# A change to a kernel

A Trainium2 kernel in Tile for eight cores. Each change is traced through the code before it is run; then its result is given, and at the end why.

## The inputs

From the reference program:

~~~python
kernel_name = 'mk_macaron_d2_jaxref_r8_421d48'
~~~

The reference program's inputs, by name, type and shape, before any split over the cores:

~~~text
L0_attn_hidden_states: bfloat16 [4, 512, 256]
L0_attn_q_w: bfloat16 [256, 256]
L0_attn_q_b: bfloat16 [256]
L0_attn_k_w: bfloat16 [256, 256]
L0_attn_k_b: bfloat16 [256]
L0_attn_v_w: bfloat16 [256, 256]
L0_attn_v_b: bfloat16 [256]
L0_attn_o_w: bfloat16 [256, 256]
L0_attn_o_b: bfloat16 [256]
L0_ffn_router_w: bfloat16 [32, 256]
L0_ffn_gate_w: bfloat16 [32, 96, 256]
L0_ffn_up_w: bfloat16 [32, 96, 256]
L0_ffn_down_w: bfloat16 [32, 256, 96]
L1_attn_D_param: bfloat16 [256]
L1_attn_log_dt: bfloat16 [256]
L1_attn_A_real_log: bfloat16 [256, 8]
L1_attn_A_imag: bfloat16 [256, 8]
L1_attn_C_re: bfloat16 [256, 8]
L1_attn_C_im: bfloat16 [256, 8]
L1_ffn_gate_w: bfloat16 [8, 256]
L1_ffn_shared_wg: bfloat16 [352, 256]
L1_ffn_shared_wu: bfloat16 [352, 256]
L1_ffn_shared_wd: bfloat16 [256, 352]
L1_ffn_exp_wg: bfloat16 [8, 176, 256]
L1_ffn_exp_wu: bfloat16 [8, 176, 256]
L1_ffn_exp_wd: bfloat16 [8, 256, 176]
~~~

## The kernel

This version passes the check below. Parts that the changes do not touch are left out, as marked.

~~~python
import numpy as np
import ml_dtypes
from concourse import mybir
from concourse.masks import make_identity
AX = ("core_a", "core_b", "hbm")
BF = mybir.dt.bfloat16
HF = mybir.dt.float16
F32 = mybir.dt.float32
ACT = mybir.ActivationFunctionType
OP = mybir.AluOpType
GROUPS = [list(range(8))]
def input_shard_spec():
    return {
        "L0_attn_hidden_states": (None, AX, None),
        "L0_attn_q_w": (AX, None),
        "L0_attn_k_w": (AX, None),
        "L0_attn_v_w": (AX, None),
        "L0_attn_o_w": (AX, None),
        "L0_ffn_gate_w": (AX, None, None),
        "L0_ffn_up_w": (AX, None, None),
        "L0_ffn_down_w": (AX, None, None),
        "L1_ffn_shared_wg": (AX, None),
# ... lines 23 to 28 left out
def kernel(tc, ins, outs):
    from contextlib import ExitStack
    with ExitStack() as es:
        build(tc, ins, outs, es)
class Op:
    def __init__(self, eng, cost, fn, lat, table, takes, bias):
        self.eng, self.cost, self.fn, self.lat = eng, cost, fn, lat
        self.table, self.takes, self.bias = table, takes, bias
        self.deps, self.users = [], []
        self.path = 0.0
        self.locks = None
        self.end = None
class Slots:
    def __init__(self, n):
        self.free = [0.0] * n
class Plan:
    LAT = {"PE": 0.2, "ACT": 0.19, "DVE": 0.13, "POOL": 0.1, "DQ": 0.35, "SP": 0.0, "IN": 0.0}
    def __init__(self):
        self.ops = []
        self.writers, self.readers = {}, {}
        self.slot_users = {}
        self.bias = 0.0
    def op(self, eng, cost, fn=None, r=(), w=(), table=None, takes=None, after=(), lat=None, bias=None):
        o = Op(eng, cost, fn, self.LAT[eng] if lat is None else lat, table, takes, self.bias if bias is None else bias)
        deps = set(after)
        for k in r:
            deps.update(self.writers.get(k, ()))
        for k in w:
            deps.update(self.writers.get(k, ()))
            deps.update(self.readers.get(k, ()))
        for k in r:
            self.readers.setdefault(k, []).append(o)
        for k in w:
            self.writers[k] = [o]
            self.readers[k] = []
        for k in (*r, *w):
            if k in self.slot_users:
                self.slot_users[k].append(o)
        if takes is not None:
            self.slot_users[takes[1]] = [o]
        o.deps = list(deps)
        for d in deps:
            d.users.append(o)
        self.ops.append(o)
        return o
    def schedule(self):
# ... lines 75 to 78 left out
        left = {o: len(o.deps) for o in self.ops}
# ... lines 80 to 82 left out
        held = {k: list(v) for k, v in self.slot_users.items()}
        holder = {}
        order = []
        while avail:
# ... lines 87 to 123 left out
            if o.takes is not None:
                slots, key = o.takes
                i = slots.free.index(min(slots.free))
                slots.free[i] = float("inf")
                holder[key] = (slots, i)
            for key in list(holder):
                h = held[key]
                if o in h:
                    h.remove(o)
                    if not h:
                        slots, i = holder.pop(key)
                        slots.free[i] = max(u.end + u.lat for u in self.slot_users[key])
            order.append(o)
            for u in o.users:
                left[u] -= 1
                if not left[u]:
                    avail.append(u)
        assert len(order) == len(self.ops)
        order.sort(key=lambda o: o.start)
        return order
class Buf:
    def __init__(self, make):
        self.make, self.tile = (make, None) if callable(make) else (None, make)
    def __getitem__(self, i):
        if self.tile is None:
            self.tile = self.make()
        return self.tile[i]
def build(tc, ins, outs, es):
    nc = tc.nc
    V, S, P, T, SY = nc.vector, nc.scalar, nc.gpsimd, nc.tensor, nc.sync
    es.enter_context(tc.manual_schedule())
    const = es.enter_context(tc.sbuf_pool(name="const", bufs=1))
    work = es.enter_context(tc.sbuf_pool(name="work", bufs=6))
    pg_pool = es.enter_context(tc.psum_pool(name="pg", bufs=2))
    pu_pool = es.enter_context(tc.psum_pool(name="pu", bufs=2))
    py_pool = es.enter_context(tc.psum_pool(name="py", bufs=2))
    pm_pool = es.enter_context(tc.psum_pool(name="pm", bufs=2))
    slots = {"pg": Slots(2), "pu": Slots(2), "py": Slots(2), "pm": Slots(2), "sg": Slots(6), "h1": Slots(6), "h": Slots(6)}
    pools = {"pg": pg_pool, "pu": pu_pool, "py": py_pool, "pm": pm_pool, "sg": work, "h1": work, "h": work}
    plan = Plan()
    plan.bias = 5000.0
    op = plan.op
    uid = [0]
    def st(shape, dt, name=None):
        uid[0] += 1
        return Buf(const.tile(list(shape), dt, name=f"{name or 't'}_{uid[0]}"))
    def rot(kind, shape, dt):
        b = Buf(lambda: pools[kind].tile(list(shape), dt, name=kind))
        return b, (slots[kind], b)
    gn = st([128, 3, 256], BF, "gn")
    un = st([128, 3, 256], BF, "un")
    xin = st([128, 2, 256], BF, "xin")
    dn = st([128, 2, 4, 96], BF, "dn")
    rn = st([40, 256], BF, "rn")
    sel = st([128, 8, 128], HF, "sel")
    an = st([128, 256], BF, "an")
    bias = st([128, 4, 256], BF, "bias")
# ... lines 181 to 195 left out
    S.dma_start(out=un[:], in_=usr)
    SY.dma_start(out=xin[:], in_=ins["L0_attn_hidden_states"][:, :, :].flatten_outer_dims().rearrange("(s p) h -> p s h", s=2))
    SY.dma_start(out=rn[0:32, :], in_=ins["L0_ffn_router_w"][:, :])
    SY.dma_start(out=rn[32:40, :], in_=ins["L1_ffn_gate_w"][:, :])
    SY.dma_start(out=dn[:, 0], in_=ins["L0_ffn_down_w"][:, 0:128, :].rearrange("e h i -> h e i"))
    SY.dma_start(out=dn[:, 1], in_=ins["L0_ffn_down_w"][:, 128:256, :].rearrange("e h i -> h e i"))
    idb_t = st([128, 128], BF, "idb")
    make_identity(nc, idb_t[:])
    idb = idb_t[:]
    idh = st([128, 128], HF, "idh")
    V.tensor_copy(out=idh[:], in_=idb)
    warm = st([128, 1], F32, "warm")
    V.memset(warm[:], 0.0)
    S.activation(out=warm[:], in_=warm[:], func=ACT.Silu)
    V.memset(sel[:].rearrange("p r c -> p (r c)"), 0.0)
    SY.dma_start(out=sel[0:32].rearrange("p r c -> p (r c)"), in_=sel_d[:, :])
    negh = st([128, 1], F32, "negh")
    P.memset(negh[:], -0.5)
    wpad = []
    for s in range(2):
        wq = st([128, 128], HF, "wpad")
        P.memset(wq[:], 0.0)
        wpad.append(wq)
    onesrow = st([128, 128], BF, "onesrow")
    P.memset(onesrow[:], 0.0)
    P.memset(onesrow[0:1, :], 1.0)
    P.memset(bias[:], 0.0)
    vxs, bds = [], []
    for s in range(2):
        vx = st([128, 8, 34], BF, "vx")
        P.memset(vx[:, :, 32:34], 1.0)
        vxs.append(vx)
        bd = st([128, 4, 4, 34], BF, "bd")
        V.memset(bd[:].rearrange("p a g c -> p (a g c)"), 0.0)
        bds.append(bd)
    convb = st([128, 2, 448], HF, "convb")
    P.memset(convb[:, :, 0:192], 0.0)
    for j, nm in enumerate(("q", "k", "v", "o")):
        SY.dma_start(out=an[32 * j:32 * j + 32, :], in_=ins[f"L0_attn_{nm}_w"][:, :])
# ... lines 235 to 246 left out
    for j, nm in enumerate(("A_real_log", "A_imag", "C_re", "C_im")):
        SY.dma_start(out=sm[:, j], in_=ins[f"L1_attn_{nm}"][:, :].rearrange("(k p) n -> p k n", p=128))
    for i, (key, at) in enumerate((("gn", 11.6), ("x", 12.1), ("rn", 12.6), ("dn", 13.4), ("sel", 14.6), ("an", 18.0),
                                   ("bias", 21.5), ("cst", 22.5), ("gn1", 27.0), ("dn1", 29.0), ("sm", 33.0))):
        plan.writers[key] = [op("IN", 0.0, lat=at, bias=1000.0 - i)]
    qw = st([128, 2, 256], BF, "qw")
    g1p = st([128, 2, 2, 14, 128], BF, "g1p")
    gu_all = [st([128, 8, 2, 2, 128], BF, "gu_all") for b in range(3)]
    d_all = [st([128, 8, 256], BF, "d_all") for b in range(3)]
    a_all = st([128, 8, 2, 128], BF, "a_all")
    g1_all = st([128, 8, 2, 2, 220], BF, "g1_all")
    d1_all = st([128, 13, 256], BF, "d1_all")
    d1_last = st([96, 256], BF, "d1_last")
# ... lines 260 to 272 left out
    last_dq = []
    def send(key, src_keys, full, out, src, us, pat="R p f -> S p R f", in_order=True, part=None):
        sem = sems.pop(0)
        def go():
            inc = cc.remote_dma_broadcast_einops(out, src() if callable(src) else src, remote_sem=sem, repeat=pat)
            cc.wait_inc(sem, inc, acquire=[full[:] if part is None else part])
        t = op("POOL", 0.06, go, r=src_keys, lat=0.45, after=[last_send[0]] if in_order and last_send[0] else [])
        last_send[0] = t
        q = op("DQ", us, None, w=[key], after=[t, *last_dq])
        last_dq[:] = [q]
        return q
    def transpose_send(kind, key, parts, width, eng, dst, dst_key, cost, dt=BF, pes=0.06):
        shape, fill, src_keys = parts
        b, takes = rot(kind, shape, dt)
        op("PE", pes * width, lambda: fill(b), r=src_keys, w=[b], takes=takes)
        f = V.tensor_copy if eng == "DVE" else S.copy
        op(eng, cost, lambda: f(out=dst, in_=b[:]), r=[b], w=[dst_key])
    def fill_gu(c):
        def f(b):
            for j, src in enumerate((gn, un)):
                for k in range(2):
                    T.transpose(b[:][:, j, k, :], src[:, c, 128 * k:128 * k + 128], idb)
        return f
    def fill_d(c):
        def f(b):
            for k in range(2):
                T.transpose(b[:][:, k, :], dn[:, k].rearrange("p e (i b) -> p b (e i)", b=3)[:, c], idb)
        return f
# ... lines 301 to 305 left out
    def fill_r(b):
        for k in range(2):
            T.transpose(b[:][:, k, :], rn[:, 128 * k:128 * k + 128], idb[0:40, 0:40])
    plan.bias = 4000.0
    transpose_send("pm", None, ([128, 2, 40], fill_r, ["rn"]), 2, "DVE", rT[:], "rT", 0.106)
    def fill_a(b):
        for k in range(2):
            T.transpose(b[:][:, k, :], an[:, 128 * k:128 * k + 128], idb)
# ... lines 314 to 316 left out
    plan.bias = 950.0
    def fill_g1(j):
        def f(b):
            for k in range(2):
                T.transpose(b[:][:, k, 0:128], gn1[:, j, 0, 128 * k:128 * k + 128], idb)
                T.transpose(b[:][:, k, 128:220], gn1[0:92, j, 1, 128 * k:128 * k + 128], idb[0:92, 0:92])
        return f
# ... lines 324 to 327 left out
    def fill_d1():
        for k in range(2):
            T.transpose(b_d1[:][:, 0, 128 * k:128 * k + 128], dn1[:, k, 0:128], idb)
            T.transpose(b_d1[:][0:92, 1, 128 * k:128 * k + 128], dn1[:, k, 128:220], idb)
    def copy_d1():
        S.copy(out=d1_t[:, 0, :], in_=b_d1[:][:, 0, :])
        S.copy(out=d1_t[0:92, 1, :], in_=b_d1[:][0:92, 1, :])
    def dma_d1():
        for b in range(14):
            m = 16 if b < 13 else 12
            q = 16 * (b % 8)
            SY.dma_start(out=d1_s[0:m, b, :], in_=d1_t[q:q + m, b // 8, :])
    op("PE", 0.25, fill_d1, r=["dn1"], w=[b_d1], takes=tk)
    op("ACT", 0.53, copy_d1, r=[b_d1], w=["d1_t"])
    op("SP", 7.0, dma_d1, r=["d1_t"], w=["d1_s"], lat=6.0)
    def arrange(j, k, b0, b1):
        def f():
            P.tensor_copy(
                out=g1p[:, j, k, b0:b1, :].rearrange("p b (r c) -> p b r c", r=8),
                in_=g1_all[:, :, j, k, 16 * b0:16 * b1].rearrange("p r (b c) -> p b r c", b=b1 - b0))
        return f
    def arrange_last(j, k):
        def f():
            P.tensor_copy(out=g1p[:, j, k, 13, 0:96].rearrange("p (r c) -> p r c", r=8), in_=g1_all[:, :, j, k, 208:220])
        return f
    def send_d1(after):
        last_send[0] = after
        send("d1", ["d1_s"], d1_all, d1_all[:].rearrange("p b h -> p (b h)"), d1_s[:, 0:13, :].rearrange("p b h -> p (b h)"), 2.367, pat="R p f -> S (R p) f")
        send("d1l", ["d1_s"], d1_last, d1_last[:], d1_s[0:12, 13, :], 0.137, pat="R p f -> S (R p) f")
    def arrange_all(after):
        for b0, b1 in ((11, 13), (0, 4), (4, 8), (8, 11)):
            for j in range(2):
                for k in range(2):
                    op("POOL", 0.06 + 0.125 * (b1 - b0), arrange(j, k, b0, b1), r=["g1"], after=[after], w=[("g1p", j, k, b0)])
                    if b0 == 11:
                        op("POOL", 0.2, arrange_last(j, k), r=["g1"], after=[after], w=[("g1p", j, k, 13)])
    smf, svf = st((128, 4, 2, 8), F32), st((128, 2, 2), F32)
# ... lines 365 to 367 left out
    wr, wi, taps = st((128, 4, 2, 8), F32), st((128, 4, 2, 8), F32), st((128, 4, 2), F32)
    diag = st([128, 4, 2, 128], HF, "diag")
    MAGIC = 12582912.0
    PI = 3.1415925
    dtb = dt_[:].unsqueeze(2).to_broadcast([128, 2, 8])
    def tt(o, a, b, f):
        P.tensor_tensor(out=o, in0=a, in1=b, op=f)
    def ts(o, a, s1, s2, f0, f1):
        P.tensor_scalar(out=o, in0=a, scalar1=s1, scalar2=s2, op0=f0, op1=f1)
    def pool(cost, *fs, r=(), w=(), after=()):
        def go():
            for f in fs:
                f()
        return op("POOL", cost, go, r=["tapq", *r], w=["tapq", *w], after=after)
    op("POOL", 0.35, lambda: (P.tensor_copy(out=smf[:], in_=sm[:]), P.tensor_copy(out=svf[:], in_=sv[:])), r=["sm"], w=["smf"])
    def exps_a():
        S.activation(out=dt_[:], in_=svf[:, 0, :], func=ACT.Exp)
        S.activation(out=ar[:], in_=smf[:, 0], func=ACT.Exp)
    def exps_b():
        S.activation(out=er[:], in_=re[:], func=ACT.Exp, scale=-1.0)
    ai, cr, ci = smf[:, 1], smf[:, 2], smf[:, 3]
    def cmul(orr, oi, a_r, a_i, b_r, b_i):
        pool(0.55, lambda: tt(t1[:], a_r, b_r, OP.mult), lambda: tt(t2[:], a_i, b_i, OP.mult))
        pool(0.55, lambda: tt(orr, t1[:], t2[:], OP.subtract), lambda: tt(t1[:], a_r, b_i, OP.mult))
        pool(0.55, lambda: tt(t2[:], a_i, b_r, OP.mult), lambda: tt(oi, t1[:], t2[:], OP.add))
    def tap_ops(after):
        plan.bias = 0.0
        pool(0.5, lambda: tt(ang[:, 1], smf[:, 1], dtb, OP.mult),
             lambda: ts(ang[:, 0], ang[:, 1], float(np.pi / 2), 0.0, OP.add, OP.add), r=["exps_a"], after=[after])
        pool(0.5, lambda: ts(rnd[:], ang[:], float(1 / (2 * np.pi)), MAGIC, OP.mult, OP.add),
             lambda: ts(rnd[:], rnd[:], -MAGIC, float(-2 * np.pi), OP.add, OP.mult))
        pool(0.6, lambda: tt(ang[:], ang[:], rnd[:], OP.add), lambda: ts(ang[:], ang[:], PI, -PI, OP.min, OP.max))
        op("ACT", 0.12, lambda: S.activation(out=cs[:], in_=ang[:], func=ACT.Sin), r=["tapq"], w=["sin"], table="silu")
        pool(0.5, lambda: tt(z[:], cs[:], er[:].unsqueeze(1).to_broadcast([128, 2, 2, 8]), OP.mult),
             lambda: ts(nr[:], z[:, 0], -1.0, 0.0, OP.add, OP.add), r=["sin", "exps_b"])
        cmul(c1[:], c2[:], cr, ci, nr[:], z[:, 1])
        pool(0.4, lambda: ts(mr[:], ar[:], -1.0, 0.0, OP.mult, OP.add), lambda: ts(mi[:], ai, -1.0, 0.0, OP.mult, OP.add))
        cmul(q1[:], q2[:], c1[:], c2[:], mr[:], mi[:])
        pool(0.6, lambda: tt(t1[:], ar[:], ar[:], OP.mult), lambda: tt(t2[:], ai, ai, OP.mult), lambda: tt(t1[:], t1[:], t2[:], OP.add))
        op("DVE", 0.17, lambda: V.reciprocal(out=inv[:], in_=t1[:]), r=["tapq"], w=["inv"])
        pool(0.4, lambda: tt(wr[:, 0], q1[:], inv[:], OP.mult), lambda: tt(wi[:, 0], q2[:], inv[:], OP.mult), r=["inv"])
        for j in range(3):
            cmul(wr[:, j + 1], wi[:, j + 1], wr[:, j], wi[:, j], z[:, 0], z[:, 1])
        def total():
            V.tensor_reduce(out=taps[:], in_=wr[:], axis=mybir.AxisListType.X, op=OP.add)
            V.tensor_scalar(out=taps[:], in0=taps[:], scalar1=2.0, scalar2=None, op0=OP.mult)
            V.tensor_tensor(out=taps[:, 0, :], in0=taps[:, 0, :], in1=svf[:, 1, :], op=OP.add)
        op("DVE", 0.6, total, r=["tapq"], w=["taps"])
        for j in range(4):
            for k in range(2):
                def mk(j=j, k=k):
                    P.tensor_scalar(out=diag[:, j, k, :], in0=idh[:], scalar1=taps[:, j, k:k + 1], scalar2=0.0, op0=OP.mult, op1=OP.add)
                op("POOL", 0.34, mk, r=["taps"], w=[("diag", j, k)])
        plan.bias = chain_bias(1)
    phase = [0]
    stats = [None, None]
    normed = [None, None]
    def chain_bias(s):
        return 3000.0 - 500.0 * s
    x = [(xin[:, 0, :], "x"), (xin[:, 1, :], "x")]
    def residual(s, b, bkey, scalar, dt=F32):
        xo = st([128, 256], dt, "x")
        xa, xk = x[s]
        if scalar is None:
            f = lambda: V.tensor_tensor(out=xo[:], in0=b[:], in1=xa, op=OP.add)
        else:
            f = lambda: V.scalar_tensor_tensor(out=xo[:], in0=b[:], scalar=scalar, in1=xa, op0=OP.mult, op1=OP.add)
        op("DVE", 0.335, f, r=[bkey, xk], w=[xo])
        x[s] = (xo[:], xo)
    def layernorm_T(s, dst, dst_key, eng="ACT"):
        xa, xk = x[s]
        s6, mv, ve, rs = st([128, 6], F32), st([128, 2], F32), st([128, 1], F32), st([128, 1], F32)
        xn = st([128, 256], HF, "xn")
        op("DVE", 0.335, lambda: V.bn_stats(out=s6[:], in_=xa), r=[xk], w=[s6])
        op("DVE", 0.075, lambda: V.bn_aggr(out=mv[:], in_=s6[:]), r=[s6], w=[mv])
        op("DVE", 0.069, lambda: V.tensor_scalar(out=ve[:], in0=mv[:, 1:2], scalar1=1e-5, scalar2=None, op0=OP.add), r=[mv], w=[ve])
        stats[s] = op("POOL", 0.505, lambda: P.tensor_tensor(out=rs[:], in0=ve[:], in1=negh[:], op=OP.pow), r=[ve], w=[rs])
        normed[s] = op("DVE", 0.323, lambda: V.tensor_scalar(out=xn[:], in0=xa, scalar1=mv[:, 0:1], scalar2=rs[:], op0=OP.subtract, op1=OP.mult), r=[xk, mv, rs], w=[xn])
        b, takes = rot("pm", [128, 2, 128], HF)
        def tr():
            for k in range(2):
                T.transpose(b[:][:, k, :], xn[:, 128 * k:128 * k + 128], idh[:])
        op("PE", 0.13, tr, r=[xn], w=[b], takes=takes)
        if eng == "ACT":
            op("ACT", 0.264, lambda: S.copy(out=dst, in_=b[:]), r=[b], w=[dst_key])
        else:
            op("DVE", 0.2, lambda: V.tensor_copy(out=dst, in_=b[:]), r=[b], w=[dst_key])
    def norm(s, eng="ACT"):
        xT = st([128, 2, 128], HF, "xT")
        layernorm_T(s, xT[:], xT, eng)
        return xT
    def router(xT, n0, n):
        b, takes = rot("pm", [128, n], F32)
        def mm():
            for k in range(2):
                T.matmul(b[:], lhsT=xT[:, k, :], rhs=rT[:, k, n0:n0 + n], start=k == 0, stop=k == 1)
        op("PE", 0.06, mm, r=[xT, "rT"], w=[b], takes=takes)
        return b
    def route0(s, xT):
        pl = router(xT, 0, 32)
        m8, nb, sm_ = st([128, 8], F32), st([128, 1], F32), st([128, 1], F32)
        th, dd, ee, em = (st([128, 32], F32) for _ in range(4))
        op("DVE", 0.1, lambda: V.max(out=m8[:], in_=pl[:]), r=[pl], w=[m8])
        op("DVE", 0.07, lambda: V.tensor_scalar(out=nb[:], in0=m8[:, 0:1], scalar1=-0.5, scalar2=None, op0=OP.mult), r=[m8], w=[nb])
        op("ACT", 0.171, lambda: S.activation(out=th[:], in_=pl[:], func=ACT.Tanh, bias=nb[:], scale=0.5), r=[pl, nb], w=[th])
        op("DVE", 0.085, lambda: V.tensor_scalar(out=dd[:], in0=th[:], scalar1=-1.0, scalar2=1.0, op0=OP.mult, op1=OP.add), r=[th], w=[dd])
        op("DVE", 0.269, lambda: V.reciprocal(out=dd[:], in_=dd[:]), r=[dd], w=[dd])
        op("DVE", 0.102, lambda: V.scalar_tensor_tensor(out=ee[:], in0=th[:], scalar=1.0, in1=dd[:], op0=OP.add, op1=OP.mult), r=[th, dd], w=[ee])
        op("DVE", 0.163, lambda: V.scalar_tensor_tensor(out=em[:], in0=pl[:], scalar=m8[:, 3:4], in1=ee[:], op0=OP.is_ge, op1=OP.mult, accum_out=sm_[:]), r=[pl, m8, ee], w=[em])
        op("DVE", 0.075, lambda: V.reciprocal(out=sm_[:], in_=sm_[:]), r=[em], w=[sm_])
        w = wpad[s]
        op("DVE", 0.146, lambda: V.tensor_scalar(out=w[:, 0:32], in0=em[:], scalar1=sm_[:], scalar2=None, op0=OP.mult), r=[em, sm_], w=[w])
        b, takes = rot("pm", [128, 128], HF)
        wT = st([128, 128], HF, "wT")
        op("PE", 0.06, lambda: T.transpose(b[:], w[:], idh[:]), r=[w], w=[b], takes=takes)
        op("DVE", 0.131, lambda: V.tensor_copy(out=wT[:], in_=b[:]), r=[b], w=[wT])
        wb = st([128, 8, 128], HF, "wb")
        for hf in range(2):
            def half(hf=hf):
                pw, takes = rot("pm", [128, 4, 128], F32)
                def mm():
                    for r in range(4):
                        T.matmul(pw[:][:, r, :], lhsT=sel[:, 4 * hf + r, :], rhs=wT[:], start=True, stop=True)
                op("PE", 0.25, mm, r=[wT, "sel"], w=[pw], takes=takes)
                op("ACT", 0.478, lambda: S.copy(out=wb[:, 4 * hf:4 * hf + 4, :], in_=pw[:]), r=[pw], w=[(wb, hf)])
            half()
        return wb
    def ffn0(s):
        xT = norm(s)
        wb = route0(s, xT)
        py, py_takes = rot("py", [128, 256], F32)
        plan.bias = 1000.0 - 100.0 * phase[0]
        for g in range(6):
            def group(g=g, b=g // 2, hf=g % 2):
                pg, tg = rot("pg", [128, 4, 128], F32)
                pu, tu = rot("pu", [128, 4, 128], F32)
                sg, ts_ = rot("sg", [128, 4, 128], HF)
                h1, t1_ = rot("h1", [128, 4, 128], HF)
                h, th_ = rot("h", [128, 4, 128], HF)
                def mm(pd, j):
                    def f():
                        for r in range(4):
                            for k in range(2):
                                T.matmul(pd[:][:, r, :], lhsT=gu_all[b][:, 4 * hf + r, j, k, :], rhs=xT[:, k, :], start=k == 0, stop=k == 1)
                    return f
                def down():
                    for r in range(4):
                        n = 4 * g + r
                        T.matmul(py[:], lhsT=h[:][:, r, :], rhs=d_all[b][:, 4 * hf + r, :], start=n == 0, stop=n == 23)
                op("PE", 0.53, mm(pg, 0), r=[xT, f"gu{b}"], w=[pg], takes=tg)
                op("ACT", 0.478, lambda: S.activation(out=sg[:], in_=pg[:], func=ACT.Silu), r=[pg], w=[sg], takes=ts_, table="silu")
                op("PE", 0.53, mm(pu, 1), r=[xT, f"gu{b}"], w=[pu], takes=tu)
                op("DVE", 0.602, lambda: V.scalar_tensor_tensor(out=h1[:], in0=sg[:], scalar=1.0 / 128, in1=pu[:], op0=OP.mult, op1=OP.mult), r=[sg, pu], w=[h1], takes=t1_)
                op("DVE", 0.335, lambda: V.tensor_tensor(out=h[:], in0=h1[:], in1=wb[:, 4 * hf:4 * hf + 4, :], op=OP.mult), r=[h1, (wb, hf)], w=[h], takes=th_)
                op("PE", 0.53, down, r=[h, f"d{b}"], w=[py], takes=py_takes if g == 0 else None)
            group()
        plan.bias = chain_bias(s)
        residual(s, py, py, 64.0)
    def ffn1(s, last=False):
        xT = norm(s)
        pl = router(xT, 32, 8)
        m8, sm_, th, em = st([128, 8], F32), st([128, 1], F32), st([128, 8], F32), st([128, 8], F32)
        w = st([128, 8, 16], HF, "w1")
        wb = st([128, 128], HF, "wb1")
        op("DVE", 0.08, lambda: V.max(out=m8[:], in_=pl[:]), r=[pl], w=[m8])
        op("ACT", 0.12, lambda: S.activation(out=th[:], in_=pl[:], func=ACT.Tanh, scale=0.5), r=[pl], w=[th])
        op("DVE", 0.07, lambda: V.tensor_scalar(out=th[:], in0=th[:], scalar1=1.0, scalar2=None, op0=OP.add), r=[th], w=[th])
        op("DVE", 0.14, lambda: V.scalar_tensor_tensor(out=em[:], in0=pl[:], scalar=m8[:, 1:2], in1=th[:], op0=OP.is_ge, op1=OP.mult, accum_out=sm_[:]), r=[pl, m8, th], w=[em])
        op("DVE", 0.07, lambda: V.tensor_scalar(out=sm_[:], in0=sm_[:], scalar1=2e-20, scalar2=None, op0=OP.add), r=[em], w=[sm_])
        op("DVE", 0.075, lambda: V.reciprocal(out=sm_[:], in_=sm_[:]), r=[sm_], w=[sm_])
        op("DVE", 0.2, lambda: V.tensor_scalar(out=w[:], in0=em[:].unsqueeze(2).to_broadcast([128, 8, 16]), scalar1=sm_[:], scalar2=2.5, op0=OP.mult, op1=OP.mult), r=[em, sm_], w=[w])
        pw, takes = rot("pm", [128, 128], HF)
        op("PE", 0.06, lambda: T.transpose(pw[:], w[:].rearrange("p e c -> p (e c)"), idh[:]), r=[w], w=[pw], takes=takes)
        op("DVE", 0.131, lambda: V.tensor_copy(out=wb[:], in_=pw[:]), r=[pw], w=[wb])
        py, py_takes = rot("py", [128, 256], F32)
        plan.bias = 1000.0 - 100.0 * phase[0]
        for b0, nb in ((11, 3), (0, 4), (4, 4), (8, 3)):
            def group(b0=b0, nb=nb):
                pg, tg = rot("pg", [128, 4, 128], F32)
                pu, tu = rot("pu", [128, 4, 128], F32)
                sg, ts_ = rot("sg", [128, 4, 128], HF)
                h1, t1_ = rot("h1", [128, 4, 128], HF)
                parts = [(128, 0, nb)] if b0 != 11 else [(128, 0, 2), (96, 2, 3)]
                def mm(pd, j):
                    def f():
                        for c in range(nb):
                            b = b0 + c
                            m = 16 if b < 13 else 12
                            for k in range(2):
                                T.matmul(pd[:][0:8 * m, c, :], lhsT=g1p[:, j, k, b, 0:8 * m], rhs=xT[:, k, :], start=k == 0, stop=k == 1)
                    return f
                def silu():
                    for np_, c0, c1_ in parts:
                        S.activation(out=sg[:][0:np_, c0:c1_, :], in_=pg[:][0:np_, c0:c1_, :], func=ACT.Silu)
                def mul():
                    for np_, c0, c1_ in parts:
                        V.scalar_tensor_tensor(out=h1[:][0:np_, c0:c1_, :], in0=sg[:][0:np_, c0:c1_, :], scalar=1.0 / 128, in1=pu[:][0:np_, c0:c1_, :], op0=OP.mult, op1=OP.mult)
                keys = lambda j: [("g1p", j, k, b0) for k in range(2)] + ([("g1p", j, k, 13) for k in range(2)] if b0 == 11 else [])
                op("PE", 0.133 * nb, mm(pg, 0), r=[xT, *keys(0)], w=[pg], takes=tg)
                op("ACT", 0.06 + 0.105 * nb, silu, r=[pg], w=[sg], takes=ts_, table="silu")
                op("PE", 0.133 * nb, mm(pu, 1), r=[xT, *keys(1)], w=[pu], takes=tu)
                op("DVE", 0.07 + 0.133 * nb, mul, r=[sg, pu], w=[h1], takes=t1_)
                if b0 != 11:
                    h, th_ = rot("h", [128, 4, 128], HF)
                    op("DVE", 0.07 + 0.067 * nb, lambda: V.tensor_tensor(out=h[:][:, 0:nb, :], in0=h1[:][:, 0:nb, :], in1=wb[:].unsqueeze(1).to_broadcast([128, nb, 128]), op=OP.mult), r=[h1, wb], w=[h], takes=th_)
                else:
                    h = h1
                def down():
                    for c in range(nb):
                        b = b0 + c
                        if b < 13:
                            T.matmul(py[:], lhsT=h[:][:, c, :], rhs=d1_all[:, b, :], start=b == 11, stop=b == 10)
                        else:
                            T.matmul(py[:], lhsT=h[:][0:96, c, :], rhs=d1_last[:], start=False, stop=False)
                op("PE", 0.133 * nb, down, r=[h, "d1", "d1l"], w=[py], takes=py_takes if b0 == 11 else None)
            group()
        plan.bias = chain_bias(s)
        residual(s, py, py, 64.0, BF if last else F32)
    def attn(s):
        xT = norm(s, "DVE")
        op("ACT", 0.1, lambda: S.activation(out=warm[:], in_=warm[:], func=ACT.Exp), w=["warm"], table="exp", after=[normed[s]]).locks = "exp"
        vx = vxs[s]
        pk, tk = rot("pm", [128, 2, 256], F32)
        pq, tq = rot("py", [128, 256], F32)
        def k_bias():
            T.matmul(pk[:][:, 0, :], lhsT=onesrow[:], rhs=bias[:, 1, :], start=True, stop=False)
        def k_mm():
            for k in range(2):
                T.matmul(pk[:][:, 0, :], lhsT=xT[:, k, :], rhs=a_all[:, :, k, 32:64], start=False, stop=k == 1)
        def v_mm():
            T.matmul(pk[:][:, 1, :], lhsT=onesrow[:], rhs=bias[:, 2, :], start=True, stop=False)
            for k in range(2):
                T.matmul(pk[:][:, 1, :], lhsT=xT[:, k, :], rhs=a_all[:, :, k, 64:96], start=False, stop=k == 1)
        def q_mm():
            for m in range(2):
                o = pq[:][:, 128 * m:128 * m + 128]
                T.matmul(o, lhsT=bias[:, 0, 128 * m:128 * m + 128], rhs=onesrow[:], start=True, stop=False)
                for k in range(2):
                    T.matmul(o, lhsT=qw[:, k, 128 * m:128 * m + 128], rhs=xT[:, k, :], start=False, stop=k == 1)
        ek, kt, eq = st([128, 256], BF, "ek"), st([128, 256], BF, "kt"), st([128, 256], BF, "eq")
        qt = st([128, 2, 128], BF, "qt")
        op("PE", 0.15, k_bias, r=["bias"], w=[pk], takes=tk, after=[stats[s]])
        op("PE", 0.3, k_mm, r=[xT, "a", pk], w=[(pk, 0)])
        def exps():
            S.activation(out=ek[:], in_=pk[:][:, 0, :], func=ACT.Exp)
        def v_fin():
            S.copy(out=vx[:, :, 0:32], in_=pk[:][:, 1, :].rearrange("p (g c) -> p g c", g=8))
            (exps_b if s else exps_a)()
        op_q = lambda: op("PE", 0.4, q_mm, r=[xT, "qw", "bias"], w=[pq], takes=tq)
        def exps_q():
            S.activation(out=eq[:], in_=pq[:], func=ACT.Exp)
        op("ACT", 0.264, exps, r=[pk, (pk, 0)], w=[ek], table="exp")
        op("PE", 0.4, v_mm, r=[xT, "a", "bias", pk, (pk, 0)], w=[(pk, 1)])
        op_q()
        oq = op("ACT", 0.264, exps_q, r=[pq], w=[eq], table="exp")
        op("ACT", 0.264 + (0.1 if s else 0.2), v_fin, r=[pk, (pk, 1), "smf"] + (["re"] if s else []), w=[vx, "exps_b" if s else "exps_a"], table="exp", after=[oq]).locks = ""
        if s == 0:
            op("POOL", 0.17, lambda: tt(re[:], ar[:], dtb, OP.mult), r=["exps_a"], w=["re"])
        def kfin():
            V.tensor_scalar(out=ek[:], in0=ek[:], scalar1=1.0, scalar2=None, op0=OP.min)
            V.scalar_tensor_tensor(out=kt[:], in0=pk[:][:, 0, :], scalar=0.0, in1=ek[:], op0=OP.max, op1=OP.add)
        def qfin():
            V.tensor_scalar(out=eq[:], in0=eq[:], scalar1=1.0, scalar2=None, op0=OP.min)
            V.scalar_tensor_tensor(out=qt[:].rearrange("p m t -> p (m t)"), in0=pq[:], scalar=0.0, in1=eq[:], op0=OP.max, op1=OP.add)
# ... lines 632 to 634 left out
        for b in range(2):
            def half(b=b):
                pkv, tkv = rot("pm", [128, 2, 34], F32)
                sl = slice(64 * b, 64 * b + 64)
                def mm():
                    for m in range(2):
                        for g in range(4):
                            T.matmul(pkv[:][32 * g:32 * g + 32, m, :], lhsT=kt[sl, 128 * m + 32 * g:128 * m + 32 * g + 32], rhs=vx[sl, 4 * m + g, :], start=True, stop=True)
                op("PE", 0.15, mm, r=[kt, vx], w=[pkv], takes=tkv)
                op("DVE", 0.133, lambda: V.tensor_tensor(out=kvp[:, 2 * b:2 * b + 2, :], in0=pkv[:], in1=cst[:].unsqueeze(1).to_broadcast([128, 2, 34]), op=OP.mult), r=[pkv, "cst"], w=[(kvp, b)])
            half()
        kva = kvas[s]
        send(kva, [(kvp, 0), (kvp, 1)], kva, kva[:], kvp[:].rearrange("p a c -> p (a c)"), 0.751, in_order=False)
        if s == 0:
            plan.bias = 700.0
            send_d1(last_send[0])
            plan.bias = chain_bias(s)
        else:
            plan.bias = 700.0
            arrange_all(last_send[0])
            tap_ops(last_send[0])
        ps, tps = rot("pu", [128, 4, 34], F32)
        bd = bds[s]
        def total():
            for r in range(8):
                T.matmul(ps[:].rearrange("p a c -> p (a c)"), lhsT=idb, rhs=kva[:, r, :], start=r == 0, stop=r == 7)
        def spread(g):
            sl = slice(32 * g, 32 * g + 32)
            f = V.tensor_copy if g < 2 else S.copy
            return lambda: f(out=bd[sl, :, g, :], in_=ps[:][sl, :, :])
        op("PE", 0.55, total, r=[kva], w=[ps], takes=tps)
        for g in range(4):
            op("DVE" if g < 2 else "ACT", 0.2, spread(g), r=[ps], w=[(bd, g)])
        pn, tpn = rot("pm", [128, 2, 4, 34], F32)
        rz = st([128, 8, 2], F32)
        at = st([128, 2, 128], BF, "at")
        atT = st([128, 2, 128], BF, "atT")
        def numer():
            for m in range(2):
                for b in range(2):
                    T.matmul(pn[:][64 * b:64 * b + 64, m].rearrange("p g c -> p (g c)"), lhsT=qt[:, m, 64 * b:64 * b + 64], rhs=bd[:, 2 * b + m].rearrange("p g c -> p (g c)"), start=True, stop=True)
        op("PE", 0.25, numer, r=[qt] + [(bd, g) for g in range(4)], w=[pn], takes=tpn)
        op("DVE", 0.081, lambda: V.tensor_scalar(out=rz[:], in0=pn[:][:, :, :, 32:34].rearrange("p m g c -> p (m g) c"), scalar1=1e-6, scalar2=None, op0=OP.add), r=[pn], w=[rz])
        op("DVE", 0.169, lambda: V.reciprocal(out=rz[:], in_=rz[:]), r=[rz], w=[rz])
        op("DVE", 0.335, lambda: V.tensor_tensor(
            out=at[:].rearrange("p m (g h e) -> p (m g) h e", g=4, h=2),
            in0=pn[:][:, :, :, 0:32].rearrange("p m g (h e) -> p (m g) h e", h=2),
            in1=rz[:].unsqueeze(3).to_broadcast([128, 8, 2, 16]), op=OP.mult), r=[pn, rz], w=[at])
        pt, tpt = rot("pm", [128, 2, 128], BF)
        def tr():
            for m in range(2):
                T.transpose(pt[:][:, m, :], at[:, m, :], idb)
        op("PE", 0.13, tr, r=[at], w=[pt], takes=tpt)
        op("ACT", 0.264, lambda: S.copy(out=atT[:], in_=pt[:]), r=[pt], w=[atT])
        po, tpo = rot("pu", [128, 256], F32)
        def out_bias():
            T.matmul(po[:], lhsT=onesrow[:], rhs=bias[:, 3, :], start=True, stop=False)
        def out_mm():
            for m in range(2):
                T.matmul(po[:], lhsT=atT[:, m, :], rhs=a_all[:, :, m, 96:128], start=False, stop=m == 1)
        op("PE", 0.15, out_bias, r=["bias", at], w=[po], takes=tpo)
        op("PE", 0.3, out_mm, r=[atT, "a"], w=[po])
        residual(s, po, po, None)
    def conv(s):
        layernorm_T(s, convb[:, :, 192 + 128 * s:320 + 128 * s], ("convb", s))
        po, tpo = rot("pm", [128, 256], F32)
        nj = 2 + 2 * s
        def mm():
            for k in range(2):
                for j in range(nj):
                    o = 192 + 128 * s - 64 * j
                    T.matmul(po[:][:, 128 * k:128 * k + 128], lhsT=convb[:, k, o:o + 128], rhs=diag[:, j, k, :], start=j == 0, stop=j == nj - 1)
        op("PE", 0.133 * nj, mm, r=[("convb", q) for q in range(s + 1)] + [("diag", j, k) for j in range(nj) for k in range(2)], w=[po], takes=tpo)
        residual(s, po, po, None)
    def gather(s):
        ev = evs[s]
        xa, xk = x[s]
        for b in range(2):
            def half(b=b):
                sl = slice(64 * b, 64 * b + 64)
                send((ev, b), [xk], ev, ev[sl], xa[sl, :], 0.728, in_order=False, part=ev[sl])
                op("SP", 0.5, lambda: SY.dma_start(out=outs[0][2 * s + b].rearrange("(r s) h -> s r h", r=8), in_=ev[sl]), r=[(ev, b)], lat=3.0)
            half()
    gens = (ffn0, attn, ffn0, ffn1, conv, lambda s: ffn1(s, True), gather)
    for i, layer in enumerate(gens):
        for s in range(2):
            plan.bias = chain_bias(s)
            phase[0] = 2 * i + s
            layer(s)
    def keep_clock(gap):
        t = pg_pool.tile([128, 4, 128], F32, name="pg")
        for i in range(int(0.55 * gap / 0.06)):
            T.matmul(t[:, i % 4, :], lhsT=idb, rhs=idb, start=True, stop=True)
    order = plan.schedule()
    busy = 11.3
    for o in order:
        if o.eng == "PE":
            if o.start - busy > 0.6:
                keep_clock(o.start - busy)
            busy = o.end
        if o.fn is not None:
            o.fn()
~~~

## The check

Each version is built for the chip and then run in the instruction-level simulator with its race detector on. The run must end, and the outputs must be finite and agree with the reference within bounds. A version can fail by a data race, a semaphore race, a deadlock, NaN or inf, wrong values, a read of memory that it has not written, or a refusal by the build. The simulator fills memory that was never written with NaN and refuses most reads of bytes that still belong to an earlier tile. Tile gives a tile its slot at its first write; tiles of one tag take their slots in the order in which the code first writes them, while other ready work may be reordered; a deadlock over slots is found when the kernel is built.

## Change 1, to the kernel above

~~~diff
--- before.py
+++ after.py
@@ -156,10 +156,10 @@
     work = es.enter_context(tc.sbuf_pool(name="work", bufs=6))
     pg_pool = es.enter_context(tc.psum_pool(name="pg", bufs=2))
     pu_pool = es.enter_context(tc.psum_pool(name="pu", bufs=2))
-    py_pool = es.enter_context(tc.psum_pool(name="py", bufs=2))
+    px_pool = es.enter_context(tc.psum_pool(name="px", bufs=1))
     pm_pool = es.enter_context(tc.psum_pool(name="pm", bufs=2))
-    slots = {"pg": Slots(2), "pu": Slots(2), "py": Slots(2), "pm": Slots(2), "sg": Slots(6), "h1": Slots(6), "h": Slots(6)}
-    pools = {"pg": pg_pool, "pu": pu_pool, "py": py_pool, "pm": pm_pool, "sg": work, "h1": work, "h": work}
+    slots = {"pg": Slots(2), "pu": Slots(2), "pm": Slots(2), "sg": Slots(6), "h1": Slots(6), "h": Slots(6)}
+    pools = {"pg": pg_pool, "pu": pu_pool, "pm": pm_pool, "sg": work, "h1": work, "h": work}
     plan = Plan()
     plan.bias = 5000.0
     op = plan.op
@@ -211,6 +211,8 @@
     SY.dma_start(out=sel[0:32].rearrange("p r c -> p (r c)"), in_=sel_d[:, :])
     negh = st([128, 1], F32, "negh")
     P.memset(negh[:], -0.5)
+    idc = st([128, 128], BF, "idc")
+    V.tensor_scalar(out=idc[:], in0=idb, scalar1=1.0 / 64, scalar2=None, op0=OP.mult)
     wpad = []
     for s in range(2):
         wq = st([128, 128], HF, "wpad")
@@ -219,6 +221,9 @@
     onesrow = st([128, 128], BF, "onesrow")
     P.memset(onesrow[:], 0.0)
     P.memset(onesrow[0:1, :], 1.0)
+    smallrow = st([128, 128], BF, "smallrow")
+    P.memset(smallrow[:], 0.0)
+    P.memset(smallrow[0:1, :], 1.0 / 64)
     P.memset(bias[:], 0.0)
     vxs, bds = [], []
     for s in range(2):
@@ -410,8 +415,8 @@
             cmul(wr[:, j + 1], wi[:, j + 1], wr[:, j], wi[:, j], z[:, 0], z[:, 1])
         def total():
             V.tensor_reduce(out=taps[:], in_=wr[:], axis=mybir.AxisListType.X, op=OP.add)
-            V.tensor_scalar(out=taps[:], in0=taps[:], scalar1=2.0, scalar2=None, op0=OP.mult)
-            V.tensor_tensor(out=taps[:, 0, :], in0=taps[:, 0, :], in1=svf[:, 1, :], op=OP.add)
+            V.tensor_scalar(out=taps[:], in0=taps[:], scalar1=2.0 / 64, scalar2=None, op0=OP.mult)
+            V.scalar_tensor_tensor(out=taps[:, 0, :], in0=svf[:, 1, :], scalar=1.0 / 64, in1=taps[:, 0, :], op0=OP.mult, op1=OP.add)
         op("DVE", 0.6, total, r=["tapq"], w=["taps"])
         for j in range(4):
             for k in range(2):
@@ -424,23 +429,19 @@
     normed = [None, None]
     def chain_bias(s):
         return 3000.0 - 500.0 * s
-    x = [(xin[:, 0, :], "x"), (xin[:, 1, :], "x")]
-    def residual(s, b, bkey, scalar, dt=F32):
-        xo = st([128, 256], dt, "x")
-        xa, xk = x[s]
-        if scalar is None:
-            f = lambda: V.tensor_tensor(out=xo[:], in0=b[:], in1=xa, op=OP.add)
-        else:
-            f = lambda: V.scalar_tensor_tensor(out=xo[:], in0=b[:], scalar=scalar, in1=xa, op0=OP.mult, op1=OP.add)
-        op("DVE", 0.335, f, r=[bkey, xk], w=[xo])
-        x[s] = (xo[:], xo)
+    xp = [Buf(px_pool.tile([128, 256], F32, name=f"xp{s}")) for s in range(2)]
+    x = [(xin[:, 0, :], "x", 1.0), (xin[:, 1, :], "x", 1.0)]
+    def accumulate(s, lhsT, rhs, start=False):
+        T.matmul(xp[s][:], lhsT=lhsT, rhs=rhs, start=start, stop=True, skip_group_check=True)
+    def residual(s):
+        x[s] = (xp[s][:], xp[s], 1.0 / 64)
     def layernorm_T(s, dst, dst_key, eng="ACT"):
-        xa, xk = x[s]
+        xa, xk, scale = x[s]
         s6, mv, ve, rs = st([128, 6], F32), st([128, 2], F32), st([128, 1], F32), st([128, 1], F32)
         xn = st([128, 256], HF, "xn")
         op("DVE", 0.335, lambda: V.bn_stats(out=s6[:], in_=xa), r=[xk], w=[s6])
         op("DVE", 0.075, lambda: V.bn_aggr(out=mv[:], in_=s6[:]), r=[s6], w=[mv])
-        op("DVE", 0.069, lambda: V.tensor_scalar(out=ve[:], in0=mv[:, 1:2], scalar1=1e-5, scalar2=None, op0=OP.add), r=[mv], w=[ve])
+        op("DVE", 0.069, lambda: V.tensor_scalar(out=ve[:], in0=mv[:, 1:2], scalar1=1e-5 * scale * scale, scalar2=None, op0=OP.add), r=[mv], w=[ve])
         stats[s] = op("POOL", 0.505, lambda: P.tensor_tensor(out=rs[:], in0=ve[:], in1=negh[:], op=OP.pow), r=[ve], w=[rs])
         normed[s] = op("DVE", 0.323, lambda: V.tensor_scalar(out=xn[:], in0=xa, scalar1=mv[:, 0:1], scalar2=rs[:], op0=OP.subtract, op1=OP.mult), r=[xk, mv, rs], w=[xn])
         b, takes = rot("pm", [128, 2, 128], HF)
@@ -462,7 +463,9 @@
             for k in range(2):
                 T.matmul(b[:], lhsT=xT[:, k, :], rhs=rT[:, k, n0:n0 + n], start=k == 0, stop=k == 1)
         op("PE", 0.06, mm, r=[xT, "rT"], w=[b], takes=takes)
-        return b
+        l = st([128, n], F32, "l")
+        op("DVE", 0.09, lambda: V.tensor_copy(out=l[:], in_=b[:]), r=[b], w=[l])
+        return l
     def route0(s, xT):
         pl = router(xT, 0, 32)
         m8, nb, sm_ = st([128, 8], F32), st([128, 1], F32), st([128, 1], F32)
@@ -495,7 +498,6 @@
     def ffn0(s):
         xT = norm(s)
         wb = route0(s, xT)
-        py, py_takes = rot("py", [128, 256], F32)
         plan.bias = 1000.0 - 100.0 * phase[0]
         for g in range(6):
             def group(g=g, b=g // 2, hf=g % 2):
@@ -512,17 +514,16 @@
                     return f
                 def down():
                     for r in range(4):
-                        n = 4 * g + r
-                        T.matmul(py[:], lhsT=h[:][:, r, :], rhs=d_all[b][:, 4 * hf + r, :], start=n == 0, stop=n == 23)
+                        accumulate(s, h[:][:, r, :], d_all[b][:, 4 * hf + r, :])
                 op("PE", 0.53, mm(pg, 0), r=[xT, f"gu{b}"], w=[pg], takes=tg)
                 op("ACT", 0.478, lambda: S.activation(out=sg[:], in_=pg[:], func=ACT.Silu), r=[pg], w=[sg], takes=ts_, table="silu")
                 op("PE", 0.53, mm(pu, 1), r=[xT, f"gu{b}"], w=[pu], takes=tu)
                 op("DVE", 0.602, lambda: V.scalar_tensor_tensor(out=h1[:], in0=sg[:], scalar=1.0 / 128, in1=pu[:], op0=OP.mult, op1=OP.mult), r=[sg, pu], w=[h1], takes=t1_)
                 op("DVE", 0.335, lambda: V.tensor_tensor(out=h[:], in0=h1[:], in1=wb[:, 4 * hf:4 * hf + 4, :], op=OP.mult), r=[h1, (wb, hf)], w=[h], takes=th_)
-                op("PE", 0.53, down, r=[h, f"d{b}"], w=[py], takes=py_takes if g == 0 else None)
+                op("PE", 0.53, down, r=[h, f"d{b}"], w=[xp[s]])
             group()
         plan.bias = chain_bias(s)
-        residual(s, py, py, 64.0)
+        residual(s)
     def ffn1(s, last=False):
         xT = norm(s)
         pl = router(xT, 32, 8)
@@ -539,7 +540,6 @@
         pw, takes = rot("pm", [128, 128], HF)
         op("PE", 0.06, lambda: T.transpose(pw[:], w[:].rearrange("p e c -> p (e c)"), idh[:]), r=[w], w=[pw], takes=takes)
         op("DVE", 0.131, lambda: V.tensor_copy(out=wb[:], in_=pw[:]), r=[pw], w=[wb])
-        py, py_takes = rot("py", [128, 256], F32)
         plan.bias = 1000.0 - 100.0 * phase[0]
         for b0, nb in ((11, 3), (0, 4), (4, 4), (8, 3)):
             def group(b0=b0, nb=nb):
@@ -576,19 +576,19 @@
                     for c in range(nb):
                         b = b0 + c
                         if b < 13:
-                            T.matmul(py[:], lhsT=h[:][:, c, :], rhs=d1_all[:, b, :], start=b == 11, stop=b == 10)
+                            accumulate(s, h[:][:, c, :], d1_all[:, b, :])
                         else:
-                            T.matmul(py[:], lhsT=h[:][0:96, c, :], rhs=d1_last[:], start=False, stop=False)
-                op("PE", 0.133 * nb, down, r=[h, "d1", "d1l"], w=[py], takes=py_takes if b0 == 11 else None)
+                            accumulate(s, h[:][0:96, c, :], d1_last[:])
+                op("PE", 0.133 * nb, down, r=[h, "d1", "d1l"], w=[xp[s]])
             group()
         plan.bias = chain_bias(s)
-        residual(s, py, py, 64.0, BF if last else F32)
+        residual(s)
     def attn(s):
         xT = norm(s, "DVE")
         op("ACT", 0.1, lambda: S.activation(out=warm[:], in_=warm[:], func=ACT.Exp), w=["warm"], table="exp", after=[normed[s]]).locks = "exp"
         vx = vxs[s]
         pk, tk = rot("pm", [128, 2, 256], F32)
-        pq, tq = rot("py", [128, 256], F32)
+        pq, tq = rot("pm", [128, 256], F32)
         def k_bias():
             T.matmul(pk[:][:, 0, :], lhsT=onesrow[:], rhs=bias[:, 1, :], start=True, stop=False)
         def k_mm():
@@ -674,7 +674,7 @@
                 for b in range(2):
                     T.matmul(pn[:][64 * b:64 * b + 64, m].rearrange("p g c -> p (g c)"), lhsT=qt[:, m, 64 * b:64 * b + 64], rhs=bd[:, 2 * b + m].rearrange("p g c -> p (g c)"), start=True, stop=True)
         op("PE", 0.25, numer, r=[qt] + [(bd, g) for g in range(4)], w=[pn], takes=tpn)
-        op("DVE", 0.081, lambda: V.tensor_scalar(out=rz[:], in0=pn[:][:, :, :, 32:34].rearrange("p m g c -> p (m g) c"), scalar1=1e-6, scalar2=None, op0=OP.add), r=[pn], w=[rz])
+        op("DVE", 0.081, lambda: V.tensor_scalar(out=rz[:], in0=pn[:][:, :, :, 32:34].rearrange("p m g c -> p (m g) c"), scalar1=1e-6, scalar2=64.0, op0=OP.add, op1=OP.mult), r=[pn], w=[rz])
         op("DVE", 0.169, lambda: V.reciprocal(out=rz[:], in_=rz[:]), r=[rz], w=[rz])
         op("DVE", 0.335, lambda: V.tensor_tensor(
             out=at[:].rearrange("p m (g h e) -> p (m g) h e", g=4, h=2),
@@ -686,35 +686,37 @@
                 T.transpose(pt[:][:, m, :], at[:, m, :], idb)
         op("PE", 0.13, tr, r=[at], w=[pt], takes=tpt)
         op("ACT", 0.264, lambda: S.copy(out=atT[:], in_=pt[:]), r=[pt], w=[atT])
-        po, tpo = rot("pu", [128, 256], F32)
         def out_bias():
-            T.matmul(po[:], lhsT=onesrow[:], rhs=bias[:, 3, :], start=True, stop=False)
+            accumulate(s, smallrow[:], bias[:, 3, :])
         def out_mm():
             for m in range(2):
-                T.matmul(po[:], lhsT=atT[:, m, :], rhs=a_all[:, :, m, 96:128], start=False, stop=m == 1)
-        op("PE", 0.15, out_bias, r=["bias", at], w=[po], takes=tpo)
-        op("PE", 0.3, out_mm, r=[atT, "a"], w=[po])
-        residual(s, po, po, None)
+                accumulate(s, atT[:, m, :], a_all[:, :, m, 96:128])
+        op("PE", 0.15, out_bias, r=["bias", at], w=[xp[s]])
+        op("PE", 0.3, out_mm, r=[atT, "a"], w=[xp[s]])
+        residual(s)
     def conv(s):
         layernorm_T(s, convb[:, :, 192 + 128 * s:320 + 128 * s], ("convb", s))
-        po, tpo = rot("pm", [128, 256], F32)
         nj = 2 + 2 * s
         def mm():
             for k in range(2):
                 for j in range(nj):
                     o = 192 + 128 * s - 64 * j
-                    T.matmul(po[:][:, 128 * k:128 * k + 128], lhsT=convb[:, k, o:o + 128], rhs=diag[:, j, k, :], start=j == 0, stop=j == nj - 1)
-        op("PE", 0.133 * nj, mm, r=[("convb", q) for q in range(s + 1)] + [("diag", j, k) for j in range(nj) for k in range(2)], w=[po], takes=tpo)
-        residual(s, po, po, None)
+                    T.matmul(xp[s][:, 128 * k:128 * k + 128], lhsT=convb[:, k, o:o + 128], rhs=diag[:, j, k, :], start=False, stop=True, skip_group_check=True)
+        op("PE", 0.133 * nj, mm, r=[("convb", q) for q in range(s + 1)] + [("diag", j, k) for j in range(nj) for k in range(2)], w=[xp[s]])
+        residual(s)
     def gather(s):
         ev = evs[s]
-        xa, xk = x[s]
+        xo = st([128, 256], BF, "xo")
+        op("DVE", 0.335, lambda: V.tensor_scalar(out=xo[:], in0=xp[s][:], scalar1=64.0, scalar2=None, op0=OP.mult), r=[xp[s]], w=[xo])
         for b in range(2):
             def half(b=b):
                 sl = slice(64 * b, 64 * b + 64)
-                send((ev, b), [xk], ev, ev[sl], xa[sl, :], 0.728, in_order=False, part=ev[sl])
+                send((ev, b), [xo], ev, ev[sl], xo[sl, :], 0.728, in_order=False, part=ev[sl])
                 op("SP", 0.5, lambda: SY.dma_start(out=outs[0][2 * s + b].rearrange("(r s) h -> s r h", r=8), in_=ev[sl]), r=[(ev, b)], lat=3.0)
             half()
+    plan.bias = 4000.0
+    for s in range(2):
+        op("PE", 0.12, lambda s=s: accumulate(s, idc[:], xin[:, s, :], True), r=["x"], w=[xp[s]])
     gens = (ffn0, attn, ffn0, ffn1, conv, lambda s: ffn1(s, True), gather)
     for i, layer in enumerate(gens):
         for s in range(2):
@@ -722,15 +724,32 @@
             phase[0] = 2 * i + s
             layer(s)
     def keep_clock(gap):
-        t = pg_pool.tile([128, 4, 128], F32, name="pg")
+        kind = next((k for k in ("pg", "pu", "pm") if held[k] < 2), None)
+        if kind is None:
+            return
+        t = pools[kind].tile([128, 4, 128], F32, name=kind)
         for i in range(int(0.55 * gap / 0.06)):
             T.matmul(t[:, i % 4, :], lhsT=idb, rhs=idb, start=True, stop=True)
     order = plan.schedule()
+    held = {"pg": 0, "pu": 0, "pm": 0}
+    kinds = {id(v): k for k, v in slots.items()}
+    left, bufs_of = {}, {}
+    for key, users in plan.slot_users.items():
+        left[key] = len(users)
+        for o in users:
+            bufs_of.setdefault(o, []).append(key)
     busy = 11.3
     for o in order:
         if o.eng == "PE":
             if o.start - busy > 0.6:
                 keep_clock(o.start - busy)
             busy = o.end
+        if o.takes is not None and kinds[id(o.takes[0])] in held:
+            held[kinds[id(o.takes[0])]] += 1
+            o.takes[1].kind = kinds[id(o.takes[0])]
         if o.fn is not None:
             o.fn()
+        for key in bufs_of.get(o, ()):
+            left[key] -= 1
+            if not left[key] and getattr(key, "kind", None):
+                held[key.kind] -= 1
~~~

### Trace

1. The hunks in order.
 - Pools: `py` (2 banks) goes and `px_pool` (`bufs=1`) comes. `slots` and `pools` lose "py".
 - `idc`: SBUF bf16 identity/64. `smallrow`: SBUF bf16, row 0 = 1/64.
 - `total()`: taps and skip term are scaled by 1/64.
 - `residual`: the SBUF x tiles go. `xp[0]`, `xp[1]` are PSUM [128,256] F32, written by `accumulate`.
 - `layernorm_T`: epsilon is multiplied by scale².
 - `router`: a DVE copy of the logits into SBUF tile `l`.
 - `ffn0`, `ffn1`: `down` accumulates into `xp[s]`.
 - `attn`: `pq` moves from "py" to "pm"; `rz` gets ×64; the output projection goes into `xp[s]`.
 - `conv`: matmuls into halves of `xp[s]`.
 - `gather`: new bf16 `xo` = 64·xp. Before the layers, one seed matmul per s.
 - `keep_clock`: picks a tag by `held`; the issue loop counts holders.

2. PSUM space. Tags pg, pu and pm take 2 banks each, so 6. `px_pool.tile(..., name=f"xp{s}")` makes two tiles with different names in a pool of `bufs=1`. Do they share one slot? `const` also has `bufs=1` and hands out many simultaneously live tiles told apart only by `name`, so names separate them. The total is 6 + 2 = 8 banks, exactly the eight there are.

3. The has_written bits. The seed runs `accumulate(s, idc[:], xin[:, s, :], True)`: M = 128, N = 256, so the first matmul clears the bank and sets bits on columns 0–255 in all four quadrants. Every later write passes `start=False`. The Trainium skill's PSUM page says such a matmul adds where the bit is set, and that VectorE reads change no bits. Can another group's start clear them? Zero regions are one bank, and each `xp` tile has its own for the whole run. Conv's `start=False` on columns 0–127 and 128–255 lies within the seeded columns. That closes it.

4. Reading a partial sum between matmuls. `bn_stats` and `normed` read `xp[s]`; later matmuls add more. The PSUM page allows a synchronised mid-group read, and every matmul says `stop=True, skip_group_check=True`. Plan order: `down` has `w=[xp[s]]`, so it follows all prior writers and readers; layernorm has `r=[xk]` with `xk = xp[s]`. The first layernorm still reads `xin` under key "x", scale 1.0. The seed is added to the plan before any layer, so the first `down` has it in `writers`. Tile adds the semaphores on the real tile. No unordered pair remains.

5. Scales. After the seed xp = x/64.
 - FFN: formerly x + 64·py, now xp + py = (x + 64·py)/64. First trip n = 0, a middle n = 12 and last n = 23 all add with no start.
 - ffn1: order 11, 12, 13, 0..10; block 13 uses 96 rows of K and writes all 128 output partitions.
 - Attention: `rz` = 1/(64·(den + 1e-6)), so `at` is 1/64 of before; the bias uses `smallrow`. Both are exact powers of two in bf16.
 - Conv: taps·2/64, plus skip·(1/64). `diag` is fp16; is underflow a problem? Its subnormal step is about 6e-8, so rounding at most 3e-8, times 64 about 2e-6 per tap. Negligible.
 - Layernorm: var/4096 + eps/4096, power −0.5 gives 64·rs; times (xp − mean) gives the former xn.
 - Final: `xo` = 64·xp, cast to bf16 as the last residual was.

6. Operand legality. GpSimd's pow in the layernorm still reads only `ve` and `negh`, in SBUF. `bn_stats`, `normed` and `xo` have one PSUM tensor input each on VectorE. The send now reads `xo`, an SBUF tile. `l` feeds max, Tanh and the `is_ge` product from SBUF, and its writer precedes them through `r=[pl]`. `idc` reads `idb` after `make_identity`; `smallrow` is fully zeroed and then row 0 set. All are written before their first read.

7. Slot jam in "pm". `v_fin` has `after=[oq]`, so `pk` is not released until `pq` has been allocated, filled and read. With two slots, does pk + pq + the transpose tile jam? `k_bias` takes pk after `stats`; `tr` takes the second slot; the DVE copy to xT frees it; `q_mm` needs xT and then takes it. `qfin` frees pq and needs no other pm tile. Thus one stream fits.

8. Could pk0 and pk1 both be held with pq0 pending? That would stop the planner. `stats[1]` of attn follows the whole of ffn0(1), whose groups have bias 900 against 1000 for ffn0(0), and attn(0) runs at bias 3000 over the 2500 of the other chain. So pk0 normally retires while ffn0(1) is still running its six groups. Even before the change, two held pk tiles would have starved a transpose, so pk1 was already exposed to this. `schedule` is partly left out, so exact times cannot be formed. Other pm holders (such as the router's `b`, pw, pkv, pn, pt) wait on no second pm tile. The `exp` lock does not bar them through a Silu: their readers are DVE or table-less ACT copies, and logits are now evacuated by DVE. Possible, not shown.

9. Tile slots against the plan. The plan releases a slot at the latest `u.end + u.lat`, and the order is sorted by start, so a taker is written after all users of the freed slot. Tile takes from a free pool, so pq can take the transpose's slot while pk keeps its own.

10. `keep_clock`. `held` rises before the taker's `fn` and falls after the last user's `fn`; it is called before the op, so `held < 2` means a slot whose users are already issued. The filler tile ends on PE itself. `held` is bound before the first call. A key listed twice is counted twice in both `left` and `bufs_of`, so it balances. `Buf` takes a `kind` attribute. No cycle.

11. Removed names. No printed line still uses `rot("py")` or `py`; any use among left-out lines cannot be seen. `x[s]` triples are unpacked only in `layernorm_T`.

12. Weighing. The riskiest new access is the long accumulation into `xp[s]` between reads; it closes with the single seeding start in a bank of its own and the `w=[xp[s]]` dependencies. The remaining risk is a "pm" jam in attention, which priorities argue against. The forecast is a pass.

Verdict before the run: it passes the check (chance of passing: 80 in 100).

### Result

The version passed the check.

## Why change 1 passed

A near version deadlocked:

~~~text
concourse.bass_interp.DeadlockException: Deadlock detected!
Tile pg_1099 (needed by I-1100, InstMatmult from kernel.py::729) is waiting for a slot of tag 'pg' (without tag= or offset=, a tile's tag is its name) of pool 'pg' (bufs=2); all of that tag's slots are held by pg_1047, pg_1074.
If the tiles on a line above must be live at the same time, raise bufs= for their tag or give some of them another tag.
Core 0, ins I-1101, InstMatmult from kernel.py::729 deadlocked waiting for instruction I-1100, InstMatmult from kernel.py::729 to start in instruction I-1101
[cut]
~~~

From that version to this one:

~~~diff
--- before.py
+++ after.py
@@ -725,8 +725,18 @@
             layer(s)
     def keep_clock(gap):
-        t = pg_pool.tile([128, 4, 128], F32, name="pg")
+        kind = next((k for k in ("pg", "pu", "pm") if held[k] < 2), None)
+        if kind is None:
+            return
+        t = pools[kind].tile([128, 4, 128], F32, name=kind)
         for i in range(int(0.55 * gap / 0.06)):
             T.matmul(t[:, i % 4, :], lhsT=idb, rhs=idb, start=True, stop=True)
     order = plan.schedule()
+    held = {"pg": 0, "pu": 0, "pm": 0}
+    kinds = {id(v): k for k, v in slots.items()}
+    left, bufs_of = {}, {}
+    for key, users in plan.slot_users.items():
+        left[key] = len(users)
+        for o in users:
+            bufs_of.setdefault(o, []).append(key)
     busy = 11.3
     for o in order:
@@ -735,4 +745,11 @@
                 keep_clock(o.start - busy)
             busy = o.end
+        if o.takes is not None and kinds[id(o.takes[0])] in held:
+            held[kinds[id(o.takes[0])]] += 1
+            o.takes[1].kind = kinds[id(o.takes[0])]
         if o.fn is not None:
             o.fn()
+        for key in bufs_of.get(o, ()):
+            left[key] -= 1
+            if not left[key] and getattr(key, "kind", None):
+                held[key.kind] -= 1
~~~

The near version broke in `keep_clock`, which adds a PSUM tile that the plan never counted. The near version always took `pg_pool.tile([128, 4, 128], F32, name="pg")`. Its message says that tile pg_1099, needed by the matmul I-1100, waits for tag 'pg' (`bufs=2`) while pg_1047 and pg_1074 hold both slots. Counted from the hunk's first line, 725, line 729 of the near version is the filler's `T.matmul`, so the waiting tile is the filler's.

The filler is written before the planned op at hand. Neither slot came free, so each holder still had a use that could not run before the filler; the message is cut and does not name those uses.

This version picks a tag with `held[k] < 2` and returns if none has one. `held` rises when a taker is issued and falls only when `left[key]` reaches 0, that is, once the last planned user has been written. A chosen slot is therefore empty or waits only on instructions already written. The rule, from the code and the message, is that an unplanned tile must not wait for a slot with a use that cannot run before it; such a slot has none.

The kernel before the change had the same unguarded filler. What protected it was only its own schedule: since it passes, no filler there waited for a slot whose release stood behind it. The rest of change 1 (the residual in `xp`, `pq` in "pm", the router's DVE copy) changed that schedule.

The long accumulation holds because each `xp[s]` is started once, in a bank of its own.

The trace in hindsight. The forecast was right. Step 10 decided it: `held < 2` means "a slot whose users are already issued". That is the protection the near version lacked, though the trace did not say that the unguarded filler would deadlock, and ranked `xp[s]` as riskiest. The pass settles, for this build and the simulator, the two `xp` tiles in a `bufs=1` pool (step 2) and the "pm" jam (step 8). Step 8 rested on the partly left-out `schedule`, and step 7's remark on `qfin` on an op whose lines are left out. The accumulation on a chip was not run; step 3 rests on the PSUM page.

To carry over. When filler work takes a tile from a pool that a hand-made schedule also uses, check that at its place in the written order some slot has no user still to come. Recheck this whenever a change shifts the schedule.
